# A change to a kernel

A Trainium2 kernel in raw Bass. Each change is traced through the code before it is run; then its result is given, and at the end why.

## The inputs

From the reference program:

~~~python
kernel_name = 'mk_flamingo_gated_d1_seqx_r8_84c938'
~~~

The reference program's inputs, by name, type and shape:

~~~text
x: float32 [32, 128, 128]
ctx_1024: float32 [32, 128, 128]
g_xattn: float32 [1]
g_ffn: float32 [1]
L0_xattn_W_qkv: float32 [128, 384]
L0_xattn_b_qkv: float32 [384]
L0_xattn_W_out: float32 [128, 128]
L0_xattn_b_out: float32 [128]
L0_ffn_Wg: float32 [128, 8]
L0_ffn_W1: float32 [8, 128, 512]
L0_ffn_b1: float32 [8, 512]
L0_ffn_W2: float32 [8, 512, 128]
L0_ffn_b2: float32 [8, 128]
~~~

## The kernel

This version passes the check below. Parts that the changes do not touch are left out, as marked.

~~~python
import struct
from contextlib import ExitStack
import concourse.bass as bass
from concourse import mybir
F32 = mybir.dt.float32
BF16 = mybir.dt.bfloat16
U32 = mybir.dt.uint32
ALU = mybir.AluOpType
ACT = mybir.ActivationFunctionType
AX = mybir.AxisListType
P = 128
GB = 4
EPS = 1e-5
Q_PARTS = (0, 0, 0, 1, 1, 2)
K_PARTS = (0, 1, 2, 0, 1, 0)
REC = 2 * P + 2
ONES_B = struct.unpack("<f", struct.pack("<I", 0x3F803F80))[0]
def flamingo_kernel(nc, x, ctx_in, g_xattn, g_ffn, w_qkv, b_qkv, w_out, b_out, wg, w1, b1, w2, b2, consts, out):
    B, L, D = x.shape
    E, _, F = w1.shape
    T = B * L
    CAP = -(-T // E)
    HEADS = 16
    HD = D // HEADS
    HV = 32
    SCALE = float(HD) ** -0.5
    NG = B // GB
    GT = GB * L
    SLOTS = len(Q_PARTS)
    HALF = P // 2
    HH = HEADS // 2
    KR = HALF - 2
    FC = F // P
    ET = CAP // P
    NONE = 2 * T
    FIRST, LAST = -8, 4 * (NG - 1) + 11
    assert L == P and D == P and CAP == 4 * P and F == 4 * P and E == 8
    with ExitStack() as ctx:
        def sb(name, shape, dt=F32):
            return ctx.enter_context(nc.sbuf_tensor(name, shape, dt))
        def ps(name, banks=2):
            return ctx.enter_context(nc.psum_tensor(name, [P, banks, 512], F32))
        def sem(name):
            return ctx.enter_context(nc.semaphore(name))
        def sem2(name):
            return [sem(name + "0"), sem(name + "1")]
        rec_dram = nc.dram_tensor("rec_dram", (T, REC), F32).ap()
        S = ps("S")
        TS = ps("TS")
        O = ps("O", 1)
        M = ps("M", 1)
        X = ps("X")
        cst = sb("cst", [P, 2 * P + GB * E + B])
        ident = cst[:, 0:P]
        iota = cst[:, 2 * P:2 * P + GB * E].rearrange("p (k e) -> p k e", e=E)
        token_code = cst[:, 2 * P + GB * E:]
# ... lines 57 to 72 left out
        zeros = sb("zeros", [P, REC])
        fence_v = sb("fence_v", [P, 5])
        fence_p = sb("fence_p", [P, 1])
        x_sb = sb("x_sb", [P, B, D])
# ... lines 77 to 94 left out
        rl = sb("rl", [P, HEADS])
        on = [sb(f"on{i}", [P, D]) for i in range(2)]
        onT = [sb(f"onT{i}", [P, L]) for i in range(2)]
        st2 = sb("st2", [P, GB, 6])
        mv2 = sb("mv2", [P, GB, 2])
        rs2 = sb("rs2", [P, 2, GB])
        rec = [sb(f"rec{i}", [P, GB, REC]) for i in range(3)]
        xn2T = sb("xn2T", [P, GT])
        lgs = sb("lgs", [P, GB, E])
        lmax = sb("lmax", [P, GB])
        ldif = sb("ldif", [P, GB, E])
        lexp = sb("lexp", [P, GB, E])
        lsum = sb("lsum", [P, GB])
# ... lines 108 to 110 left out
        seen = sb("seen", [P, E], BF16)
        seen_g = sb("seen_g", [P, E])
        at_e = sb("at_e", [P, GB, E])
        loc = sb("loc", [P, GB])
        over = sb("over", [P, GB])
        base = sb("base", [P, GB])
        slot = [sb(f"slot{i}", [P, GB], U32) for i in range(3)]
        w1s = [sb(f"w1s{i}", [P, F]) for i in range(2)]
        w2s = [sb(f"w2s{i}", [P, FC, D]) for i in range(2)]
        b1_all = sb("b1_all", [P, E, FC])
        b2_all = sb("b2_all", [P, E, D])
        b1_act = [sb(f"b1_act{i}", [P, 1, FC]) for i in range(2)]
        b1_dve = [sb(f"b1_dve{i}", [P, 1, FC]) for i in range(2)]
# ... lines 124 to 128 left out
        yb = sb("yb", [P, CAP])
        gate2 = [sb(f"gate2_{i}", [P, ET]) for i in range(2)]
        tok = [sb(f"tok{i}", [P, ET], U32) for i in range(2)]
        fin = [sb(f"fin{i}", [P, ET, D]) for i in range(2)]
        s_cst, s_wqkv, s_bias, s_late = sem("s_cst"), sem("s_wqkv"), sem("s_bias"), sem("s_late")
        s_zero, s_vset, s_tanh, s_pset, s_gain = sem("s_zero"), sem("s_vset"), sem("s_tanh"), sem("s_pset"), sem("s_gain")
        x_in = [sem(f"x_in{i}") for i in range(4)]
        c_in, m_in = sem2("c_in"), sem2("m_in")
        q_in, k_in = [sem(f"q_in{i}") for i in range(3)], [sem(f"k_in{i}") for i in range(3)]
        x1_out = [sem(f"x1_out{i}") for i in range(3)]
        sent = [sem(f"sent{i}") for i in range(3)]
        p_cT, p_xT, p_q, p_k, p_v = sem("p_cT"), sem("p_xT"), sem("p_q"), sem("p_k"), sem("p_v")
        g_zero = sem("g_zero")
        g_vals, a_pad, v_pad, g_pad = sem("g_vals"), sem("a_pad"), sem("v_pad"), sem("g_pad")
        p_back, a_O = sem("p_back"), sem("a_O")
        p_S, p_m, p_T, p_O, p_oT, p_at = sem("p_S"), sem("p_m"), sem("p_T"), sem("p_O"), sem("p_oT"), sem("p_at")
        p_nT, p_lg, p_pos = sem("p_nT"), sem("p_lg"), sem("p_pos")
# ... lines 146 to 149 left out
        v_rl, v_on, v_x1, v_st2, v_mv2, g_xn2 = sem("v_rl"), sem("v_on"), sem("v_x1"), sem("v_st2"), sem("v_mv2"), sem("g_xn2")
        v_lg, v_ldif, v_route, v_mask, v_pos, v_place, v_slot = (sem("v_lg"), sem("v_ldif"), sem("v_route"), sem("v_mask"),
                                                                sem("v_pos"), sem("v_place"), sem("v_slot"))
        g_e1, g_rs1, g_e2, g_rs2, g_xb, q_split, k_split = (sem("g_e1"), sem("g_rs1"), sem("g_e2"), sem("g_rs2"), sem("g_xb"),
                                                           sem("q_split"), sem("k_split"))
# ... lines 155 to 161 left out
        x_v = x.rearrange("b p d -> p b d")
        out_v = out.rearrange("b p d -> p b d")
# ... lines 164 to 166 left out
        def is_batch(n):
            return 0 <= n < B
        def is_group(g):
            return 0 <= g < NG
        BATCH_TASKS = ("m", "at", "back", "oT")
        def x_tasks(c):
            j, g = c % GB, c // GB
            first = {1: ("v", g), 2: ("cT", g + 2), 3: ("k", g + 2)}.get(j)
            third = {2: ("lg", g - 2), 3: ("pos", g - 2)}.get(j)
            if g + 2 == 0:
                first, third = (first, ("k", 0)) if j == 2 else (None if j == 3 else first, third)
            second = {1: ("nT", g - 2), 2: ("xT", g + 2), 3: ("q", g + 2)}.get(j)
            bank0 = [("at", c - 5), second]
            bank1 = [first, third]
            bank2 = [("m", c - 1), ("back", c - 4), ("oT", c - 4)]
            ok = lambda t: t is not None and (is_batch(t[1]) if t[0] in BATCH_TASKS else is_group(t[1]))
            return [[t for t in bank if ok(t)] for bank in (bank0, bank1, bank2)]
        before = {}
# ... lines 185 to 195 left out
        o_out = O[:, 0, 0:2 * L]
        def bank_free(eng, name, idx):
            t = before[(name, idx)]
            if t is not None:
                eng.wait_ge(emptied[t[0]], t[1] + 1)
        def split(eng, ops, side, H):
            p = H % 2
            eng.wait_ge((a_q, a_k)[side], H + 1)
            if H >= 1:
                eng.wait_ge((q_split, k_split)[side], H)
            first = parts[side][p][:, 0, :]
            ops.tensor_tensor(rest[side][:], full[side][:], first, ALU.subtract)
            ops.tensor_tensor(parts[side][p][:, 1, :], full[side][:], first, ALU.subtract).then_inc((q_rest, k_rest)[side], 1)
            eng.wait_ge((q_rest, k_rest)[side], H + 1)
            ops.tensor_tensor(parts[side][p][:, 2, :], rest[side][:], parts[side][p][:, 1, :],
                              ALU.subtract).then_inc((q_split, k_split)[side], 1)
        ZEROED = 8
        def zeros_sent(p):
            return 16 * len(range(p, ZEROED, 3))
        def run_steps(step_fn):
            for c in range(FIRST, LAST + 1):
                step_fn(c)
        block = ctx.enter_context(nc.Block())
        @block.sync
        def _(sp):
            sp.dma_start(x_sb[:, 0:GB, :], x_v[:, 0:GB, :]).then_inc(x_in[0], 16)
            sp.dma_start(c_sb[0][:], ctx_v[:, 0:GB, :]).then_inc(c_in[0], 16)
            sp.dma_start(cst[:], consts).then_inc(s_cst, 16)
            sp.dma_start(wqkv[:], w_qkv).then_inc(s_wqkv, 16)
            for i in range(2):
                for a in range(2):
                    at = i * D + a * HALF
                    sp.dma_start(bqk[a * HALF:(a + 1) * HALF, i:i + 1],
                                 b_qkv[at:at + HALF].rearrange("(h d o) -> d h o", d=HD, o=1),
                                 allow_slow_non_contiguous=True).then_inc(s_bias, 16)
            sp.dma_start(gains[:, 0:1], g_xattn.rearrange("(a n) -> a n", a=1).broadcast_to([P, 1])).then_inc(s_gain, 16)
            sp.dma_start(gains[:, 1:2], g_ffn.rearrange("(a n) -> a n", a=1).broadcast_to([P, 1])).then_inc(s_gain, 16)
            def load_w1(e):
                sp.dma_start(w1s[e % 2][:], w1[e]).then_inc(w1_in[e % 2], 16)
            def load_w2(e):
                sp.dma_start(w2s[e % 2][:], w2[e].rearrange("(f p) n -> p f n", p=P)).then_inc(w2_in[e % 2], 16)
            def late_loads():
                sp.dma_start(x_sb[:, GB:2 * GB, :], x_v[:, GB:2 * GB, :]).then_inc(x_in[1], 16)
                sp.dma_start(bv[:], b_qkv[2 * D:3 * D].rearrange("(a n) -> a n", a=1).broadcast_to([P, D])).then_inc(s_late, 16)
                sp.dma_start(bout[:], b_out.rearrange("(a n) -> a n", a=1).broadcast_to([P, D])).then_inc(s_late, 16)
                sp.dma_start(wout[:], w_out).then_inc(s_late, 16)
                sp.dma_start(wg_sb[:], wg).then_inc(s_late, 16)
            pieces = ([("k", s) for part in range(3) for s in range(SLOTS) if K_PARTS[s] == part] +
                      [("q", s) for s in range(SLOTS)])
            def pack(H, lo, hi):
# ... lines 246 to 254 left out
                for i in range(lo, hi):
                    side, s = pieces[i]
                    part = (K_PARTS if side == "k" else Q_PARTS)[s]
                    if i % SLOTS == 0:
                        sp.wait_ge(a_k if side == "k" else a_q, H + 1)
                    elif part == 1:
                        sp.wait_ge(k_rest if side == "k" else q_rest, H + 1)
                    elif part == 2:
                        sp.wait_ge(k_split if side == "k" else q_split, H + 1)
                    dst = (kp if side == "k" else qp)[H % 3][s:P:HD, :, :]
                    src = parts[side == "k"][H % 2][:, part, :]
                    sp.dma_start(dst, src).then_inc((k_in if side == "k" else q_in)[H % 3], 16)
            def step(c):
                j, g = c % GB, c // GB
                loads, stores = j == 0 and is_group(g + 2), j == 0 and is_group(g - 2)
                if is_batch(c - 1):
                    n, p = c - 1, (c - 1) % 2
                    G = n // GB
# ... lines 273 to 279 left out
                            pack(0, 0, 2 * SLOTS)
                    elif j < 3:
                        pack(g + 1, 4 * j, 4 * j + 4)
                if stores:
                    sp.wait_ge(v_x1, GB * (g - 2) + GB)
                    sl = bass.ds((g - 2) * GB, GB)
                    sp.dma_start(out_v[:, sl, :], rec[(g - 2) % 3][:, :, D:2 * D]).then_inc(x1_out[(g - 2) % 3], 16)
                if loads and g + 2 >= 1:
                    if g + 2 >= 2:
                        sp.wait_ge(p_cT, g + 1)
                    sp.dma_start(c_sb[g % 2][:], ctx_v[:, bass.ds((g + 2) * GB, GB), :]).then_inc(c_in[g % 2], 16)
                if c == -8:
                    late_loads()
                if c == -2:
                    sp.dma_start(x_sb[:, 2 * GB:3 * GB, :], x_v[:, 2 * GB:3 * GB, :]).then_inc(x_in[2], 16)
                if c == 0:
                    sp.dma_start(x_sb[:, 3 * GB:, :], x_v[:, 3 * GB:, :]).then_inc(x_in[3], 16)
                if c == B + 2:
                    for e in range(2):
                        load_w1(e)
                        load_w2(e)
                    sp.dma_start(b1_all[:], b1.rearrange("e (f p) -> p e f", p=P),
                                 allow_slow_non_contiguous=True).then_inc(b12_in, 16)
                    sp.dma_start(b2_all[:], b2.rearrange("(a e) n -> a (e n)", a=1).broadcast_to([P, E * D])).then_inc(b12_in, 16)
            run_steps(step)
            def load_xe(e):
                sp.dma_start(xe[e % 2][:], rec_v[e][:, :, 0:D]).then_inc(xe_in[e % 2], 16)
            def load_xr(e):
                sp.dma_start(xr[e % 2][:], rec_v[e][:, :, D:REC]).then_inc(xr_in[e % 2], 16)
            for p in range(3):
                sp.wait_ge(sent[p], zeros_sent(p) + 16 * GB * len(range(p, NG, 3)))
            for e in range(2):
                load_xe(e)
            for e in range(2):
                load_xr(e)
            sp.wait_ge(p_eT, 1)
            load_xe(2)
# ... lines 317 to 320 left out
                    sp.wait_ge(p_eT, e)
                    load_xe(e + 1)
                sp.wait_ge(p_Y, e - 1)
                load_w2(e)
                sp.wait_ge(v_fin, e - 1)
                load_xr(e)
            for p in range(3):
                sp.wait_ge(x1_out[p], 16 * len(range(p, NG, 3)))
            for p in range(2):
                sp.wait_ge(fin_out[p], 16 * ET * (E // 2))
        @block.tensor
        def _(pe):
            def group_task(name, idx):
                bank_free(pe, name, idx)
                if name == "cT":
                    pe.wait_ge(c_in[idx % 2], 16 * (idx // 2) + 16)
                    if idx == 0:
                        pe.wait_ge(s_cst, 16)
# ... lines 339 to 341 left out
                elif name == "xT":
                    pe.wait_ge(a_xn, idx + 1)
                    for k in range(GB):
                        mm = nc.tensor.transpose(X[:, 0, k * L:(k + 1) * L], xn[:, k, :], ident)
                    mm.then_inc(p_xT, 1)
                elif name == "k":
                    pe.wait_ge(a_cT, idx + 1)
                    if idx == 0:
                        pe.wait_ge(s_vset, 1)
                    nc.tensor.matmul(X[:, 1, :], wk_dh[:], cT[idx % 2][:], start=True, stop=True).then_inc(p_k, 1)
                elif name == "q":
                    pe.wait_ge(a_xT, idx + 1)
                    nc.tensor.matmul(X[:, 0, :], wq_dh[:], xnT[:], start=True, stop=True).then_inc(p_q, 1)
                elif name == "v":
                    for k in range(GB):
                        mm = nc.tensor.matmul(X[:, 1, k * L:(k + 1) * L], cT[idx % 2][:, k * L:(k + 1) * L],
                                              wqkv[:, 2 * D:3 * D], start=True, stop=True)
                    mm.then_inc(p_v, 1)
                elif name == "nT":
                    pe.wait_ge(g_xn2, idx + 1)
                    for k in range(GB):
                        mm = nc.tensor.transpose(X[:, 0, k * L:(k + 1) * L], rec[idx % 3][:, k, 0:D], ident)
                    mm.then_inc(p_nT, 1)
                elif name == "lg":
                    pe.wait_ge(a_nT, idx + 1)
                    for k in range(GB):
                        mm = nc.tensor.matmul(X[:, 1, k * E:(k + 1) * E], xn2T[:, k * L:(k + 1) * L], wg_sb[:],
                                              start=True, stop=True)
                    mm.then_inc(p_lg, 1)
                elif name == "pos":
                    pe.wait_ge(v_mask, idx + 1)
                    for k in range(GB):
                        o = X[:, 1, k * E:(k + 1) * E]
# ... lines 375 to 420 left out
            def step(c):
# ... lines 422 to 431 left out
                if is_batch(c - 1):
                    bank_free(pe, "m", c - 1)
                    pe.wait_ge(v_red, 4 * c)
                    nc.tensor.transpose(m_out, negm[(c - 1) % 2][:], ident).then_inc(p_m, 1)
                for t in at_q[0]:
                    group_task(t[0], t[1])
                if is_batch(c - 5):
                    bank_free(pe, "at", c - 5)
                    pe.wait_ge(a_oT, c - 4)
                    nc.tensor.matmul(X[:, 0, 0:D], onT[(c - 5) % 2][:], wout_g[:], start=True, stop=True).then_inc(p_at, 1)
                if is_batch(c - 3):
                    values(c - 3, 0, 0)
# ... lines 444 to 468 left out
            def turn(e):
                pe.wait_ge(xe_in[e % 2], 16 * (e // 2) + 16)
                if e >= 2:
                    pe.wait_ge(a_eT, e - 1)
                for t in range(ET):
                    mm = nc.tensor.transpose(S[:, e % 2, t * P:(t + 1) * P], xe[e % 2][:, t, 0:D], ident)
                mm.then_inc(p_eT, 1)
            def hidden(e):
                pe.wait_ge(a_eT, e + 1)
                pe.wait_ge(w1_in[e % 2], 16 * (e // 2) + 16)
                for f in range(FC):
                    if e >= 1:
                        pe.wait_ge(a_H if f % 2 == 0 else v_H, 2 * (e - 1) + f // 2 + 1)
                    bank = (TS[:, 0, :], O[:, 0, :], TS[:, 1, :], M[:, 0, :])[f]
                    nc.tensor.matmul(bank, w1s[e % 2][:, f * P:(f + 1) * P], xeT[e % 2][:], start=True, stop=True).then_inc(p_H, 1)
            def outputs(e):
                pe.wait_ge(a_H, 2 * e + 2)
                pe.wait_ge(v_H, 2 * e + 2)
                pe.wait_ge(w2_in[e % 2], 16 * (e // 2) + 16)
                if e >= 2:
                    pe.wait_ge(v_yb, e - 1)
                for t in range(ET):
                    for f in range(FC):
                        mm = nc.tensor.matmul(X[:, e % 2, t * P:(t + 1) * P], hid[e % 2][:, f, t * P:(t + 1) * P],
                                              w2s[e % 2][:, f, :], start=(f == 0), stop=(f == FC - 1))
                mm.then_inc(p_Y, 1)
# ... lines 495 to 508 left out
        def _(act):
            def proj(side, H):
                act.wait_ge((p_q, p_k)[side], H + 1)
                if H >= 1:
                    act.wait_ge((q_split, k_split)[side], H)
                bias = bq_s[:, 0:1] if side == 0 else bqk[:, 1:2]
                nc.scalar.activation(full[side][:], X[:, side, :], ACT.Identity, bias=bias,
                                     scale=(SCALE, 1.0)[side]).then_inc((a_qf, a_kf)[side], 1)
            def first_part(side, H):
                act.wait_ge((a_qf, a_kf)[side], H + 1)
                if H >= 2:
                    act.wait_ge((q_in, k_in)[side][(H - 2) % 3], 16 * SLOTS * ((H - 2) // 3 + 1))
                nc.scalar.activation(parts[side][H % 2][:, 0, :], full[side][:], ACT.Copy).then_inc((a_q, a_k)[side], 1)
            def normed1(H, ks):
                if ks[0] == 0:
                    act.wait_ge(v_nm, H + 1)
                    if H >= 1:
                        act.wait_ge(p_xT, H)
                for k in ks:
                    row = x_sb[:, bass.ds(H * GB + k, 1), :].rearrange("p o d -> p (o d)")
                    mm = nc.scalar.activation(xn[:, k, :], row, ACT.Identity, bias=nm1[:, k:k + 1], scale=rs1[:, 1, k:k + 1])
                return mm
            def exps(n, u, a):
                if n >= 2 and u == 0 and a == 0:
                    act.wait_ge(p_O, n - 1)
                act.wait_ge(p_T, 2 * (2 * n + u) + a + 1)
                first = (2 * a + u) * 4 * L
                nc.scalar.activation(prob[n % 2][:, first:first + 4 * L], TS[:, a, :], ACT.Exp).then_inc(a_exp, 1)
            def step(c):
# ... lines 538 to 554 left out
                if j == (2 if g + 2 else 1) and is_group(g + 2):
                    H = g + 2
# ... lines 557 to 576 left out
                if j == 2 and is_group(g + 2):
                    H = g + 2
                    act.wait_ge(p_xT, H + 1)
                    if H >= 1:
                        act.wait_ge(p_q, H)
                    nc.scalar.activation(xnT[:], X[:, 0, :], ACT.Copy).then_inc(a_xT, 1)
                if j == 3 and is_group(g + 2):
                    proj(0, g + 2)
                if j == 1 and is_group(g - 2):
                    G = g - 2
                    act.wait_ge(p_nT, G + 1)
                    nc.scalar.activation(xn2T[:], X[:, 0, :], ACT.Copy).then_inc(a_nT, 1)
                if j == 3 and is_group(g + 2) and g + 2 != 0:
                    first_part(1, g + 2)
                if j == 3 and is_group(g + 2):
                    first_part(0, g + 2)
# ... lines 593 to 596 left out
                        act.wait_ge(p_at, n - 1)
                    nc.scalar.activation(onT[n % 2][:], oT_out, ACT.Copy).then_inc(a_oT, 1)
                if j == 1 and g + 2 == 0:
                    normed1(0, (0, 1, 2, 3)).then_inc(a_xn, 1)
                elif j == 1 and is_group(g + 2):
                    normed1(g + 2, (0, 1))
                if j == 2 and is_group(g - 2):
                    G = g - 2
                    act.wait_ge(v_ldif, G + 1)
                    nc.scalar.activation(lexp[:], ldif[:], ACT.Exp).then_inc(a_lexp, 1)
            nc.scalar.memzero(qp[0][:]).then_inc(a_pad, 1)
            run_steps(step)
            def expert(e):
                p = e % 2
# ... lines 611 to 621 left out
            def load_b1(e):
                nc.scalar.activation(b1_act[e % 2][:], b1_all[:, bass.ds(e, 1), :], ACT.Copy)
# ... lines 624 to 628 left out
        def _(dve):
            V = nc.vector
            def fence(i):
                return V.tensor_tensor(fence_v[:, i:i + 1], ident[:, 0:1], ident[:, 0:1], ALU.mult)
            def top(n, u):
                if n >= 2 and u == 0:
                    dve.wait_ge(p_m, n - 1)
                for a in range(2):
                    dve.wait_ge(p_S, 2 * (2 * n + u) + a + 1)
                    first = a * HH + 4 * u
                    V.tensor_reduce(negm[n % 2][:, first:first + 4], S[:, a, :].rearrange("p (h k) -> p h k", k=L),
                                    AX.X, ALU.max, negate=True).then_inc(v_red, 1)
            def lower_part(n):
                dve.wait_ge(a_m, n + 1)
                V.tensor_tensor(mrow[n % 2][:, 1, :], m_out, mrow[n % 2][:, 0, :], ALU.subtract).then_inc(v_m, 1)
            def normalise(n):
                o = back_out.rearrange("p (h a v) -> p a h v", a=2, v=HV // 2)
                dve.wait_ge(p_back, n + 1)
                if n >= 1:
                    dve.wait_ge(v_on, n)
                V.reciprocal(rl[:].rearrange("p (a h) -> p a h", a=2), o[:, :, :, HD]).then_inc(v_rl, 1)
                dve.wait_ge(v_rl, n + 1)
                if n >= 2:
                    dve.wait_ge(p_oT, n - 1)
                for a in range(2):
                    mm = V.tensor_tensor(on[n % 2][:, a * HALF:(a + 1) * HALF].rearrange("p (h d) -> p h d", d=HD),
                                         o[:, a, :, 0:HD],
                                         rl[:, a * HH:(a + 1) * HH].unsqueeze(2).broadcast_to([P, HH, HD]), ALU.mult)
                mm.then_inc(v_on, 1)
            def residual(n):
                dve.wait_ge(p_at, n + 1)
                dve.wait_ge(g_xb, n // GB + 1)
                G, row1 = n // GB, rec[n // GB % 3][:, n % GB, D:2 * D]
                if n % GB == 0 and G >= 3:
                    dve.wait_ge(sent[G % 3], zeros_sent(G % 3) + 16 * GB * (G // 3))
                    dve.wait_ge(x1_out[G % 3], 16 * (G // 3))
                row = x_sb[:, bass.ds(n, 1), :].rearrange("p o d -> p (o d)")
                V.tensor_tensor(row1, X[:, 0, 0:D], row, ALU.add).then_inc(v_x1, 1)
                dve.wait_ge(v_x1, n + 1)
                V.bn_stats(st2[:, n % GB, :], row1).then_inc(v_st2, 1)
            def moments2(G):
                dve.wait_ge(v_st2, GB * G + GB)
                fence(1)
                for k in range(GB):
                    mm = V.bn_aggr(mv2[:, k, :], st2[:, k, :])
                mm.then_inc(v_mv2, 1)
            def moments1(H):
                if H >= 1:
                    dve.wait_ge(a_xn, H)
                else:
                    dve.wait_ge(x_in[0], 16)
                if H in (1, 2, 3):
                    dve.wait_ge(x_in[H], 16)
                fence(2)
                for k in range(GB):
                    row = x_sb[:, bass.ds(H * GB + k, 1), :].rearrange("p o d -> p (o d)")
                    mm = V.bn_stats(st1[:, k, :], row)
                mm.then_inc(v_st1, 1)
            def gathered1(H):
                dve.wait_ge(v_st1, H + 1)
                fence(4)
                for k in range(GB):
                    mm = V.bn_aggr(mv1[:, k, :], st1[:, k, :])
                mm.then_inc(v_mv1, 1)
            def offset1(H):
                dve.wait_ge(g_rs1, H + 1)
                V.scalar_tensor_tensor(nm1[:], mv1[:, :, 0], -1.0, rs1[:, 1, :], ALU.mult, ALU.mult).then_inc(v_nm, 1)
            def value_rows(G):
                dve.wait_ge(p_v, G + 1)
                if G == 0:
                    dve.wait_ge(g_vals, 4)
                if G >= 2:
                    dve.wait_ge(p_O, GB * (G - 2) + GB)
                for a in range(2):
                    to = vals[G % 2][:, :, a * HH:(a + 1) * HH, a * (HV // 2):a * (HV // 2) + HD]
                    val = X[:, 1, :].rearrange("p (k h d) -> p k h d", k=GB, d=HD)[:, :, a * HH:(a + 1) * HH, :]
                    bias = bv[:, a * HALF:(a + 1) * HALF].rearrange("p (h d) -> p h d", d=HD)
                    mm = V.tensor_tensor(to, val, bias.unsqueeze(1).broadcast_to([P, GB, HH, HD]), ALU.add)
                mm.then_inc(v_v, 1)
            ROUTE = 4
            def route(G):
                def done(i):
                    dve.wait_ge(v_route, ROUTE * G + i)
                dve.wait_ge(v_lg, G + 1)
                V.tensor_reduce(lmax[:], lgs[:], AX.X, ALU.max).then_inc(v_route, 1)
                V.tensor_reduce(seen_g[:], mask[:].rearrange("p k e -> p e k"), AX.X, ALU.add)
                done(1)
                V.tensor_tensor(cand[:], lgs[:], lmax[:].unsqueeze(2).broadcast_to([P, GB, E]), ALU.is_lt).then_inc(v_route, 1)
                V.tensor_tensor(ldif[:], lgs[:], lmax[:].unsqueeze(2).broadcast_to([P, GB, E]), ALU.subtract).then_inc(v_ldif, 1)
                done(2)
                V.scalar_tensor_tensor(cand[:], cand[:], float(E), iota, ALU.mult, ALU.add).then_inc(v_route, 1)
                V.tensor_tensor(seen[:], seen[:], seen_g[:], ALU.add)
                done(3)
                V.tensor_reduce(choice[:], cand[:], AX.X, ALU.min).then_inc(v_route, 1)
                done(4)
                V.tensor_tensor(mask[:], iota, choice[:].unsqueeze(2).broadcast_to([P, GB, E]), ALU.is_equal).then_inc(v_mask, 1)
            PLACE = 2
            def logits(G):
                dve.wait_ge(p_lg, G + 1)
                if G >= 1:
                    dve.wait_ge(v_slot, G)
                V.tensor_copy(lgs[:].rearrange("p k e -> p (k e)"), X[:, 1, 0:GB * E]).then_inc(v_lg, 1)
            def positions(G):
                dve.wait_ge(p_pos, G + 1)
                V.tensor_tensor(at_e[:].rearrange("p k e -> p (k e)"), X[:, 1, 0:GB * E],
                                mask[:].rearrange("p k e -> p (k e)"), ALU.mult).then_inc(v_pos, 1)
            def place(G):
                def done(i):
                    dve.wait_ge(v_place, PLACE * G + i)
                dve.wait_ge(v_pos, G + 1)
                dve.wait_ge(a_lexp, G + 1)
                V.tensor_reduce(loc[:], at_e[:], AX.X, ALU.add)
                V.tensor_reduce(lsum[:], lexp[:], AX.X, ALU.add).then_inc(v_place, 1)
                V.tensor_copy(rec[G % 3][:, :, 2 * D + 1], token_code[:, bass.ds(G * GB, GB)])
                done(1)
                V.tensor_scalar(over[:], loc[:], float(CAP), float(NONE), ALU.is_ge, ALU.mult)
                V.scalar_tensor_tensor(base[:], choice[:], float(CAP), loc[:], ALU.mult, ALU.add).then_inc(v_place, 1)
                V.reciprocal(rec[G % 3][:, :, 2 * D], lsum[:])
                done(2)
                V.tensor_tensor(slot[G % 3][:], base[:], over[:], ALU.add).then_inc(v_slot, 1)
            def ones_in(i):
                V.memset(kp[i][:].rearrange("p h n -> p (h n)").bitcast(F32), ONES_B).then_inc(v_pad, 1)
            def weights():
                dve.wait_ge(s_wqkv, 16)
                V.tensor_copy(wk_dh[:].rearrange("p (a d h) -> p a d h", a=2, d=HD),
                              wqkv[:, D:2 * D].rearrange("p (a h d) -> p a d h", a=2, d=HD))
                V.tensor_copy(wq_dh[:].rearrange("p (a d h) -> p a d h", a=2, d=HD),
                              wqkv[:, 0:D].rearrange("p (a h d) -> p a d h", a=2, d=HD)).then_inc(s_vset, 1)
            def step(c):
# ... lines 758 to 764 left out
                if is_batch(c - 5):
                    residual(c - 5)
                if is_batch(c - 4):
                    normalise(c - 4)
                if j == 0 and is_group(g - 2):
                    moments2(g - 2)
                if j == 1 and is_group(g + 2):
                    gathered1(g + 2)
                if c == -7:
                    weights()
                if is_batch(c):
                    top(c, 1)
                if j == 2 and is_group(g - 2):
                    logits(g - 2)
                if j == 3 and is_group(g - 2):
                    positions(g - 2)
                if j == 2 and is_group(g - 2):
                    route(g - 2)
                if j == 3 and is_group(g - 2):
                    place(g - 2)
                if c == -6:
                    split(dve, V, 1, 0)
                if c == -5:
                    split(dve, V, 0, 0)
                if j == 0 and is_group(g + 2):
                    moments1(g + 2)
                if j == 1 and is_group(g + 2):
                    offset1(g + 2)
                if c == -7:
                    dve.wait_ge(s_bias, 64)
                    V.tensor_scalar(bq_s[:], bqk[:, 0:1], SCALE, None, ALU.mult).then_inc(s_vset, 1)
                    ones_in(1)
            ones_in(0)
# ... lines 798 to 810 left out
            def relus(e):
                p = e % 2
                for f in (1, 3):
                    dve.wait_ge(p_H, 4 * e + f + 1)
                    if e >= 2 and f == 1:
                        dve.wait_ge(p_Y, e - 1)
                    if f == 1 and e < E - 1:
                        if e >= 1:
                            dve.wait_ge(v_H, 2 * e)
                        load_b1(e + 1)
                    V.tensor_scalar(hid[p][:, f, :], (O if f == 1 else M)[:, 0, :], b1_dve[p][:, 0, f:f + 1], 0.0, ALU.add, ALU.max).then_inc(v_H, 1)
            def load_b1(e):
                return V.tensor_copy(b1_dve[e % 2][:], b1_all[:, bass.ds(e, 1), :])
            def finish(e):
# ... lines 825 to 828 left out
                V.tensor_scalar(gate2[p][:], xr[p][:, :, D], tg[:, 1:2], None, ALU.mult).then_inc(v_gate2, 1)
                V.tensor_scalar(tok[p][:], xr[p][:, :, D + 1], -1.0, float(NONE), ALU.mult, ALU.add).then_inc(v_tok, 1)
                dve.wait_ge(p_Y, e + 1)
                if e >= 1:
                    dve.wait_ge(v_fin, e)
                V.tensor_tensor(yb[:].rearrange("p (t n) -> p t n", n=D), X[:, p, :].rearrange("p (t n) -> p t n", n=D),
                                b2_all[:, bass.ds(e, 1), :].broadcast_to([P, ET, D]), ALU.add).then_inc(v_yb, 1)
                dve.wait_ge(v_yb, e + 1)
                for t in range(ET):
# ... lines 838 to 849 left out
        def _(pool):
            G_ = nc.gpsimd
            def fence():
                return G_.tensor_tensor(fence_p[:], pool_c[:, 0, 0:1], pool_c[:, 0, 0:1], ALU.add).then_inc(g_fence, 1)
            def root(H, mv, rs, ready, e):
                pool.wait_ge(ready, H + 1)
                G_.tensor_tensor(rs[:, 0, :], mv[:, :, 1], pool_c[:, 0, :], ALU.add).then_inc(e, 1)
                pool.wait_ge(e, H + 1)
                return G_.tensor_tensor(rs[:, 1, :], rs[:, 0, :], pool_c[:, 1, :], ALU.pow)
            def norm2(G):
                to, spread = rec[G % 3][:, :, 0:D], [P, GB, D]
                root(G, mv2, rs2, v_mv2, g_e2)
                G_.tensor_tensor(to, rec[G % 3][:, :, D:2 * D], mv2[:, :, 0:1].broadcast_to(spread), ALU.subtract).then_inc(g_rs2, 1)
                pool.wait_ge(g_rs2, G + 1)
                G_.tensor_tensor(to, to, rs2[:, 1, :].unsqueeze(2).broadcast_to(spread), ALU.mult).then_inc(g_xn2, 1)
            def scatter(G):
                p = G % 3
                if G == 0:
                    for q in range(3):
                        pool.wait_ge(sent[q], zeros_sent(q))
                pool.wait_ge(v_slot, G + 1)
                if G == NG - 1:
                    pool.wait_ge(g_fence, NG - 1)
                fence()
                for k in range(GB):
                    G_.indirect_dma_start(rec_dram, bass.IndirectOffsetOnAxis(slot[p][:, k:k + 1], 0), rec[p][:, k, :], None,
                                          bounds_check=T - 1, oob_is_err=False).then_inc(sent[p], 16)
            def step(c):
                j, g = c % GB, c // GB
                if j == 0 and is_group(g - 2):
                    norm2(g - 2)
                if j == 0 and g - 3 == NG - 2:
                    scatter(NG - 2)
                if j == 1 and is_group(g + 2):
                    root(g + 2, mv1, rs1, v_mv1, g_e1).then_inc(g_rs1, 1)
                if c == -7:
                    for i in (1, 2):
                        G_.memset(qp[i][:].rearrange("p h n -> p (h n)").bitcast(F32), 0.0).then_inc(g_pad, 1)
                for i in ((c - 1,) if 0 <= c - 1 < ZEROED else ()):
                    zero_records(i)
                if j == 1 and is_group(g + 1) and g + 1 != 0:
                    split(pool, G_, 0, g + 1)
                if j == 2 and is_group(g + 1):
                    H = g + 1
                    pool.wait_ge(a_xn, H + 1)
                    if H <= 0:
                        pool.wait_ge(s_vset, 3)
                    rows = x_sb[:, bass.ds(H * GB, GB), :]
                    G_.tensor_tensor(rows, rows, bout_g[:].unsqueeze(1).broadcast_to([P, GB, D]), ALU.add).then_inc(g_xb, 1)
                if j == 3 and is_group(g + 2) and g + 2 != 0:
                    split(pool, G_, 1, g + 2)
                if j == 3 and is_group(g - 2) and g - 2 != NG - 2:
                    scatter(g - 2)
            def zero_records(i):
                pool.dma_start(rec_dram[i * (T // ZEROED):(i + 1) * (T // ZEROED), :].rearrange("(p a) c -> p a c", p=P),
                               zeros[:].unsqueeze(1).broadcast_to([P, T // P // ZEROED, REC])).then_inc(sent[i % 3], 16)
            G_.memset(pool_c[:, 0, :], EPS)
            G_.memset(pool_c[:, 1, :], -0.5).then_inc(s_pset, 1)
            G_.memset(zeros[:], 0.0).then_inc(s_zero, 1)
            pool.wait_ge(s_zero, 1)
            for i in range(2):
                G_.memset(vals[i][:], 0.0).then_inc(g_zero, 1)
            pool.wait_ge(g_zero, 2)
            for i in range(2):
                for a in range(2):
                    one = a * (HV // 2) + HD
                    G_.memset(vals[i][:, :, a * HH:(a + 1) * HH, one:one + 1], 1.0).then_inc(g_vals, 1)
            pool.wait_ge(s_pset, 1)
            run_steps(step)
            def rows_out(e):
                p = e % 2
                pool.wait_ge(v_fin, e + 1)
                pool.wait_ge(v_tok, e + 1)
                pool.wait_ge(g_fence, NG + e)
                fence()
                for t in range(ET):
                    G_.indirect_dma_start(out_rows, bass.IndirectOffsetOnAxis(tok[p][:, t:t + 1], 0), fin[p][:, t, :], None,
                                          bounds_check=T - 1, oob_is_err=False).then_inc(fin_out[p], 16)
            for p in range(3):
                pool.wait_ge(x1_out[p], 16 * len(range(p, NG, 3)))
            for e in range(E):
                rows_out(e)
_INS = ['x', 'ctx_1024', 'g_xattn', 'g_ffn', 'L0_xattn_W_qkv', 'L0_xattn_b_qkv', 'L0_xattn_W_out', 'L0_xattn_b_out',
        'L0_ffn_Wg', 'L0_ffn_W1', 'L0_ffn_b1', 'L0_ffn_W2', 'L0_ffn_b2']
def kernel(**inputs):
    import numpy as _np
# ... lines 936 to 940 left out
    for name in _INS:
        a = _np.ascontiguousarray(inputs[name])
        arrays[f"in_{name}_dram"] = a
        args.append(nc.dram_tensor(f"in_{name}_dram", a.shape, _mybir.dt.from_np(a.dtype), kind="ExternalInput").ap())
    n_b, n_e, n_k = inputs['x'].shape[0], inputs['L0_ffn_Wg'].shape[1], GB
    tokens = _np.arange(n_b * P, dtype=_np.float32).reshape(n_b, P).T
    consts = _np.concatenate([_np.eye(P), _np.triu(_np.ones((P, P)), 1),
                              _np.tile(_np.arange(n_e), (P, n_k)), 2 * n_b * P - tokens], axis=1).astype(_np.float32)
    arrays["in_consts_dram"] = consts
    args.append(nc.dram_tensor("in_consts_dram", consts.shape, _mybir.dt.float32, kind="ExternalInput").ap())
    shape = tuple(inputs['x'].shape)
    args.append(nc.dram_tensor("out_0_dram", shape, _mybir.dt.float32, kind="ExternalOutput").ap())
# ... lines 953 to 956 left out
~~~

## The check

Each version is built for the chip and then run in the instruction-level simulator with its race detector on. The run must end, and the outputs must be finite and agree with the reference within bounds. A version can fail by a data race, a semaphore race, a deadlock, NaN or inf, wrong values, a read of memory that it has not written, or a refusal by the build. The simulator fills memory that was never written with NaN and refuses most reads of bytes that still belong to an earlier tile.

## Change 1, to the kernel above

~~~diff
--- before.py
+++ after.py
@@ -33,7 +33,8 @@
     FC = F // P
     ET = CAP // P
     NONE = 2 * T
-    FIRST, LAST = -8, 4 * (NG - 1) + 11
+    FIRST, LAST = -8, 4 * (NG + 2) + 3
+    RB = 4
     assert L == P and D == P and CAP == 4 * P and F == 4 * P and E == 8
     with ExitStack() as ctx:
         def sb(name, shape, dt=F32):
@@ -98,7 +99,7 @@
         st2 = sb("st2", [P, GB, 6])
         mv2 = sb("mv2", [P, GB, 2])
         rs2 = sb("rs2", [P, 2, GB])
-        rec = [sb(f"rec{i}", [P, GB, REC]) for i in range(3)]
+        rec = [sb(f"rec{i}", [P, GB, REC]) for i in range(RB)]
         xn2T = sb("xn2T", [P, GT])
         lgs = sb("lgs", [P, GB, E])
         lmax = sb("lmax", [P, GB])
@@ -114,7 +115,7 @@
         loc = sb("loc", [P, GB])
         over = sb("over", [P, GB])
         base = sb("base", [P, GB])
-        slot = [sb(f"slot{i}", [P, GB], U32) for i in range(3)]
+        slot = [sb(f"slot{i}", [P, GB], U32) for i in range(RB)]
         w1s = [sb(f"w1s{i}", [P, F]) for i in range(2)]
         w2s = [sb(f"w2s{i}", [P, FC, D]) for i in range(2)]
         b1_all = sb("b1_all", [P, E, FC])
@@ -132,11 +133,11 @@
         fin = [sb(f"fin{i}", [P, ET, D]) for i in range(2)]
         s_cst, s_wqkv, s_bias, s_late = sem("s_cst"), sem("s_wqkv"), sem("s_bias"), sem("s_late")
         s_zero, s_vset, s_tanh, s_pset, s_gain = sem("s_zero"), sem("s_vset"), sem("s_tanh"), sem("s_pset"), sem("s_gain")
-        x_in = [sem(f"x_in{i}") for i in range(4)]
+        x_in = [sem(f"x_in{i}") for i in range(NG)]
         c_in, m_in = sem2("c_in"), sem2("m_in")
         q_in, k_in = [sem(f"q_in{i}") for i in range(3)], [sem(f"k_in{i}") for i in range(3)]
-        x1_out = [sem(f"x1_out{i}") for i in range(3)]
-        sent = [sem(f"sent{i}") for i in range(3)]
+        x1_out = [sem(f"x1_out{i}") for i in range(RB)]
+        sent = [sem(f"sent{i}") for i in range(RB)]
         p_cT, p_xT, p_q, p_k, p_v = sem("p_cT"), sem("p_xT"), sem("p_q"), sem("p_k"), sem("p_v")
         g_zero = sem("g_zero")
         g_vals, a_pad, v_pad, g_pad = sem("g_vals"), sem("a_pad"), sem("v_pad"), sem("g_pad")
@@ -172,10 +173,10 @@
         def x_tasks(c):
             j, g = c % GB, c // GB
             first = {1: ("v", g), 2: ("cT", g + 2), 3: ("k", g + 2)}.get(j)
-            third = {2: ("lg", g - 2), 3: ("pos", g - 2)}.get(j)
+            third = {1: ("lg", g - 3), 2: ("pos", g - 3)}.get(j)
             if g + 2 == 0:
                 first, third = (first, ("k", 0)) if j == 2 else (None if j == 3 else first, third)
-            second = {1: ("nT", g - 2), 2: ("xT", g + 2), 3: ("q", g + 2)}.get(j)
+            second = {0: ("nT", g - 3), 2: ("xT", g + 2), 3: ("q", g + 2)}.get(j)
             bank0 = [("at", c - 5), second]
             bank1 = [first, third]
             bank2 = [("m", c - 1), ("back", c - 4), ("oT", c - 4)]
@@ -211,7 +212,7 @@
                               ALU.subtract).then_inc((q_split, k_split)[side], 1)
         ZEROED = 8
         def zeros_sent(p):
-            return 16 * len(range(p, ZEROED, 3))
+            return 16 * len(range(p, ZEROED, RB))
         def run_steps(step_fn):
             for c in range(FIRST, LAST + 1):
                 step_fn(c)
@@ -283,17 +284,16 @@
                 if stores:
                     sp.wait_ge(v_x1, GB * (g - 2) + GB)
                     sl = bass.ds((g - 2) * GB, GB)
-                    sp.dma_start(out_v[:, sl, :], rec[(g - 2) % 3][:, :, D:2 * D]).then_inc(x1_out[(g - 2) % 3], 16)
+                    sp.dma_start(out_v[:, sl, :], rec[(g - 2) % RB][:, :, D:2 * D]).then_inc(x1_out[(g - 2) % RB], 16)
                 if loads and g + 2 >= 1:
                     if g + 2 >= 2:
                         sp.wait_ge(p_cT, g + 1)
                     sp.dma_start(c_sb[g % 2][:], ctx_v[:, bass.ds((g + 2) * GB, GB), :]).then_inc(c_in[g % 2], 16)
                 if c == -8:
                     late_loads()
-                if c == -2:
-                    sp.dma_start(x_sb[:, 2 * GB:3 * GB, :], x_v[:, 2 * GB:3 * GB, :]).then_inc(x_in[2], 16)
-                if c == 0:
-                    sp.dma_start(x_sb[:, 3 * GB:, :], x_v[:, 3 * GB:, :]).then_inc(x_in[3], 16)
+                if j == 2 and 2 <= g + 3 < NG:
+                    rows = slice((g + 3) * GB, (g + 4) * GB)
+                    sp.dma_start(x_sb[:, rows, :], x_v[:, rows, :]).then_inc(x_in[g + 3], 16)
                 if c == B + 2:
                     for e in range(2):
                         load_w1(e)
@@ -306,8 +306,8 @@
                 sp.dma_start(xe[e % 2][:], rec_v[e][:, :, 0:D]).then_inc(xe_in[e % 2], 16)
             def load_xr(e):
                 sp.dma_start(xr[e % 2][:], rec_v[e][:, :, D:REC]).then_inc(xr_in[e % 2], 16)
-            for p in range(3):
-                sp.wait_ge(sent[p], zeros_sent(p) + 16 * GB * len(range(p, NG, 3)))
+            for p in range(RB):
+                sp.wait_ge(sent[p], zeros_sent(p) + 16 * GB * len(range(p, NG, RB)))
             for e in range(2):
                 load_xe(e)
             for e in range(2):
@@ -324,8 +324,8 @@
                 load_w2(e)
                 sp.wait_ge(v_fin, e - 1)
                 load_xr(e)
-            for p in range(3):
-                sp.wait_ge(x1_out[p], 16 * len(range(p, NG, 3)))
+            for p in range(RB):
+                sp.wait_ge(x1_out[p], 16 * len(range(p, NG, RB)))
             for p in range(2):
                 sp.wait_ge(fin_out[p], 16 * ET * (E // 2))
         @block.tensor
@@ -360,7 +360,7 @@
                 elif name == "nT":
                     pe.wait_ge(g_xn2, idx + 1)
                     for k in range(GB):
-                        mm = nc.tensor.transpose(X[:, 0, k * L:(k + 1) * L], rec[idx % 3][:, k, 0:D], ident)
+                        mm = nc.tensor.transpose(X[:, 0, k * L:(k + 1) * L], rec[idx % RB][:, k, 0:D], ident)
                     mm.then_inc(p_nT, 1)
                 elif name == "lg":
                     pe.wait_ge(a_nT, idx + 1)
@@ -582,8 +582,8 @@
                     nc.scalar.activation(xnT[:], X[:, 0, :], ACT.Copy).then_inc(a_xT, 1)
                 if j == 3 and is_group(g + 2):
                     proj(0, g + 2)
-                if j == 1 and is_group(g - 2):
-                    G = g - 2
+                if j == 0 and is_group(g - 3):
+                    G = g - 3
                     act.wait_ge(p_nT, G + 1)
                     nc.scalar.activation(xn2T[:], X[:, 0, :], ACT.Copy).then_inc(a_nT, 1)
                 if j == 3 and is_group(g + 2) and g + 2 != 0:
@@ -600,8 +600,8 @@
                     normed1(0, (0, 1, 2, 3)).then_inc(a_xn, 1)
                 elif j == 1 and is_group(g + 2):
                     normed1(g + 2, (0, 1))
-                if j == 2 and is_group(g - 2):
-                    G = g - 2
+                if j == 1 and is_group(g - 3):
+                    G = g - 3
                     act.wait_ge(v_ldif, G + 1)
                     nc.scalar.activation(lexp[:], ldif[:], ACT.Exp).then_inc(a_lexp, 1)
             nc.scalar.memzero(qp[0][:]).then_inc(a_pad, 1)
@@ -658,10 +658,10 @@
             def residual(n):
                 dve.wait_ge(p_at, n + 1)
                 dve.wait_ge(g_xb, n // GB + 1)
-                G, row1 = n // GB, rec[n // GB % 3][:, n % GB, D:2 * D]
-                if n % GB == 0 and G >= 3:
-                    dve.wait_ge(sent[G % 3], zeros_sent(G % 3) + 16 * GB * (G // 3))
-                    dve.wait_ge(x1_out[G % 3], 16 * (G // 3))
+                G, row1 = n // GB, rec[n // GB % RB][:, n % GB, D:2 * D]
+                if n % GB == 0 and G >= RB:
+                    dve.wait_ge(sent[G % RB], zeros_sent(G % RB) + 16 * GB * (G // RB))
+                    dve.wait_ge(x1_out[G % RB], 16 * (G // RB))
                 row = x_sb[:, bass.ds(n, 1), :].rearrange("p o d -> p (o d)")
                 V.tensor_tensor(row1, X[:, 0, 0:D], row, ALU.add).then_inc(v_x1, 1)
                 dve.wait_ge(v_x1, n + 1)
@@ -675,10 +675,7 @@
             def moments1(H):
                 if H >= 1:
                     dve.wait_ge(a_xn, H)
-                else:
-                    dve.wait_ge(x_in[0], 16)
-                if H in (1, 2, 3):
-                    dve.wait_ge(x_in[H], 16)
+                dve.wait_ge(x_in[H], 16)
                 fence(2)
                 for k in range(GB):
                     row = x_sb[:, bass.ds(H * GB + k, 1), :].rearrange("p o d -> p (o d)")
@@ -739,13 +736,13 @@
                 dve.wait_ge(a_lexp, G + 1)
                 V.tensor_reduce(loc[:], at_e[:], AX.X, ALU.add)
                 V.tensor_reduce(lsum[:], lexp[:], AX.X, ALU.add).then_inc(v_place, 1)
-                V.tensor_copy(rec[G % 3][:, :, 2 * D + 1], token_code[:, bass.ds(G * GB, GB)])
+                V.tensor_copy(rec[G % RB][:, :, 2 * D + 1], token_code[:, bass.ds(G * GB, GB)])
                 done(1)
                 V.tensor_scalar(over[:], loc[:], float(CAP), float(NONE), ALU.is_ge, ALU.mult)
                 V.scalar_tensor_tensor(base[:], choice[:], float(CAP), loc[:], ALU.mult, ALU.add).then_inc(v_place, 1)
-                V.reciprocal(rec[G % 3][:, :, 2 * D], lsum[:])
+                V.reciprocal(rec[G % RB][:, :, 2 * D], lsum[:])
                 done(2)
-                V.tensor_tensor(slot[G % 3][:], base[:], over[:], ALU.add).then_inc(v_slot, 1)
+                V.tensor_tensor(slot[G % RB][:], base[:], over[:], ALU.add).then_inc(v_slot, 1)
             def ones_in(i):
                 V.memset(kp[i][:].rearrange("p h n -> p (h n)").bitcast(F32), ONES_B).then_inc(v_pad, 1)
             def weights():
@@ -768,27 +765,28 @@
                     normalise(c - 4)
                 if j == 0 and is_group(g - 2):
                     moments2(g - 2)
-                if j == 1 and is_group(g + 2):
+                if j == 1 and is_group(g + 2) and g + 2 != 1:
                     gathered1(g + 2)
                 if c == -7:
                     weights()
                 if is_batch(c):
                     top(c, 1)
-                if j == 2 and is_group(g - 2):
-                    logits(g - 2)
-                if j == 3 and is_group(g - 2):
-                    positions(g - 2)
-                if j == 2 and is_group(g - 2):
-                    route(g - 2)
-                if j == 3 and is_group(g - 2):
-                    place(g - 2)
+                if j == 1 and is_group(g - 3):
+                    logits(g - 3)
+                    route(g - 3)
+                if j == 2 and is_group(g - 3):
+                    positions(g - 3)
+                    place(g - 3)
                 if c == -6:
                     split(dve, V, 1, 0)
+                    moments1(1)
                 if c == -5:
+                    gathered1(1)
                     split(dve, V, 0, 0)
-                if j == 0 and is_group(g + 2):
+                    offset1(1)
+                if j == 0 and is_group(g + 2) and g + 2 != 1:
                     moments1(g + 2)
-                if j == 1 and is_group(g + 2):
+                if j == 1 and is_group(g + 2) and g + 2 != 1:
                     offset1(g + 2)
                 if c == -7:
                     dve.wait_ge(s_bias, 64)
@@ -857,15 +855,15 @@
                 pool.wait_ge(e, H + 1)
                 return G_.tensor_tensor(rs[:, 1, :], rs[:, 0, :], pool_c[:, 1, :], ALU.pow)
             def norm2(G):
-                to, spread = rec[G % 3][:, :, 0:D], [P, GB, D]
+                to, spread = rec[G % RB][:, :, 0:D], [P, GB, D]
                 root(G, mv2, rs2, v_mv2, g_e2)
-                G_.tensor_tensor(to, rec[G % 3][:, :, D:2 * D], mv2[:, :, 0:1].broadcast_to(spread), ALU.subtract).then_inc(g_rs2, 1)
+                G_.tensor_tensor(to, rec[G % RB][:, :, D:2 * D], mv2[:, :, 0:1].broadcast_to(spread), ALU.subtract).then_inc(g_rs2, 1)
                 pool.wait_ge(g_rs2, G + 1)
                 G_.tensor_tensor(to, to, rs2[:, 1, :].unsqueeze(2).broadcast_to(spread), ALU.mult).then_inc(g_xn2, 1)
             def scatter(G):
-                p = G % 3
+                p = G % RB
                 if G == 0:
-                    for q in range(3):
+                    for q in range(RB):
                         pool.wait_ge(sent[q], zeros_sent(q))
                 pool.wait_ge(v_slot, G + 1)
                 if G == NG - 1:
@@ -878,8 +876,6 @@
                 j, g = c % GB, c // GB
                 if j == 0 and is_group(g - 2):
                     norm2(g - 2)
-                if j == 0 and g - 3 == NG - 2:
-                    scatter(NG - 2)
                 if j == 1 and is_group(g + 2):
                     root(g + 2, mv1, rs1, v_mv1, g_e1).then_inc(g_rs1, 1)
                 if c == -7:
@@ -898,11 +894,11 @@
                     G_.tensor_tensor(rows, rows, bout_g[:].unsqueeze(1).broadcast_to([P, GB, D]), ALU.add).then_inc(g_xb, 1)
                 if j == 3 and is_group(g + 2) and g + 2 != 0:
                     split(pool, G_, 1, g + 2)
-                if j == 3 and is_group(g - 2) and g - 2 != NG - 2:
-                    scatter(g - 2)
+                if j == 3 and is_group(g - 3):
+                    scatter(g - 3)
             def zero_records(i):
                 pool.dma_start(rec_dram[i * (T // ZEROED):(i + 1) * (T // ZEROED), :].rearrange("(p a) c -> p a c", p=P),
-                               zeros[:].unsqueeze(1).broadcast_to([P, T // P // ZEROED, REC])).then_inc(sent[i % 3], 16)
+                               zeros[:].unsqueeze(1).broadcast_to([P, T // P // ZEROED, REC])).then_inc(sent[i % RB], 16)
             G_.memset(pool_c[:, 0, :], EPS)
             G_.memset(pool_c[:, 1, :], -0.5).then_inc(s_pset, 1)
             G_.memset(zeros[:], 0.0).then_inc(s_zero, 1)
@@ -925,8 +921,8 @@
                 for t in range(ET):
                     G_.indirect_dma_start(out_rows, bass.IndirectOffsetOnAxis(tok[p][:, t:t + 1], 0), fin[p][:, t, :], None,
                                           bounds_check=T - 1, oob_is_err=False).then_inc(fin_out[p], 16)
-            for p in range(3):
-                pool.wait_ge(x1_out[p], 16 * len(range(p, NG, 3)))
+            for p in range(RB):
+                pool.wait_ge(x1_out[p], 16 * len(range(p, NG, RB)))
             for e in range(E):
                 rows_out(e)
 _INS = ['x', 'ctx_1024', 'g_xattn', 'g_ffn', 'L0_xattn_W_qkv', 'L0_xattn_b_qkv', 'L0_xattn_W_out', 'L0_xattn_b_out',
~~~

### Trace

1. Hunks in the diff's order.
   - `LAST` becomes `4 * (NG + 2) + 3`; `RB = 4` is new.
   - `rec`, `slot`, `x1_out` and `sent` go from 3 to `RB` copies; `x_in` has `NG` semaphores.
   - `x_tasks`: `nT` moves to j=0 of g-3 (bank X0); `lg` to j=1 and `pos` to j=2 of g-3 (bank X1).
   - `zeros_sent`, the SP stores and all final waits go modulo `RB`.
   - `x_sb` loads for groups 2 and up are issued one per group at j=2.
   - ACT: `xn2T` copy at j=0, `lexp` at j=1, both for g-3.
   - DVE: `residual` waits modulo `RB`; `moments1` waits `x_in[H]`; `logits`+`route` at j=1, `positions`+`place` at j=2 of g-3; the group 1 moments chain moves to c=-6 and c=-5.
   - Pool: `norm2` keeps j=0 of g-2; every `scatter` goes to j=3 of g-3; zero records go modulo `RB`.

2. Sizes. CAP = 512 and E = 8 give T = 4096, B = 32, NG = 8. `LAST` = 43; at c=43, g=10 and j=3, so `scatter(7)` is the last routing action. `nT(7)`, `lg(7)` and `pos(7)` fall at c=40, 41 and 42, so every group is handled. The extra `rec` costs 4·258·4 = 4128 bytes per partition and the extra `slot` 16; the space total cannot be formed from the printed lines.

3. Zero and scatter counts. `zeros_sent(p)` = 16·2 = 32 for each of p = 0..3. `residual` of group 4 waits `sent[0]` ≥ 32 + 64 = 96: two zero DMAs and the four DMAs of `scatter(0)`. `scatter(4)` cannot start before `v_slot` reaches 5, which lies after that wait on DVE. The final value is 32 + 128 = 160, the value SP waits for. Only full counts are waited for, which is what the Trainium skill's DMA page demands. These close.

4. Ring reuse. `scatter(G)` is at c = 4G+15; the first `residual` of G+4 is at c = 4G+21 and waits on both `sent` and `x1_out`. `slot[G % RB]` is rewritten by DVE after the same wait. Closed.

5. `fence_p` on Pool. `scatter(6)` at c=39 and `scatter(7)` at c=43 have no other Pool wait between them, but `pool.wait_ge(g_fence, NG - 1)` needs 7, the fences of scatters 0 to 6. Between scatters 5 (c=35) and 6 stands `norm2(7)` at c=36, with its wait on `g_e2`. Closed.

6. Early group 1 chain: can DVE's `offset1(1)` at c=-5 hang, given that Pool's `root(1)` stays at c=-3? Pool's steps c=-6 to -4 hold no wait, so `root(1)` is reached and waits only `v_mv1` ≥ 2, given by `gathered1(1)` ahead of it on DVE. `moments1(1)` waits `a_xn` ≥ 1, so ACT has finished `normed1(0)` before `rs1` and `nm1` are rewritten. `x_in[1]` comes from `late_loads` at c=-8. Closed.

7. `x_sb` loads: g=-1 gives group 2 at c=-2, g=0 group 3 at c=2, g=4 group 7 at c=18. `moments1` of those groups stands at c=0, 4 and 20, each behind `x_in[H]`. Closed.

8. `logits(g-3)` at j=1 needs `lg` behind `v(g)` in X1. The call site of `value_rows` is left out, so that order is not judged. Otherwise `route` to `pos` (`v_mask`), `positions` (`p_pos`) and `place` (`a_lexp`) keep their chain. `ldif` and `lexp` are reused behind `v_slot` and `a_lexp`.

9. Moving `logits` also moves the waits that travelled with it. `mv2` is a single buffer. DVE writes it in `moments2(G)`: `V.bn_aggr(mv2[:, k, :], st2[:, k, :])`. Pool reads it in `norm2(G)`, in `root` (`mv[:, :, 1]`) and in the subtract (`mv2[:, :, 0:1]`). `moments2` itself waits only `v_st2`, DVE's own semaphore. What keeps `moments2(G+1)` behind the reads of `norm2(G)`?

10. Before the change, `moments2(G+1)` stood at c = 4G+12 and `logits(G)` at c = 4G+10. `logits` waited `p_lg`, behind `a_nT`, `p_nT` and `g_xn2` ≥ G+1, so Pool's reads were over. Now `logits(G)` stands at c = 4G+13, one step after the write. That cover is gone.

11. Other cover, first trip: G=0, `moments2(1)` at c=12. DVE ran `offset1(4)` at c=9, waiting `g_rs1` ≥ 5, raised by a Pool instruction issued after `norm2(0)`. The GPSIMD page says each core starts its next instruction after its share of the previous one, and completion needs all cores, so those reads are finished. Such cover lasts while g+2 is a group, up to G=3. For G=4, Pool's `split(pool, G_, 0, 7)` at c=25 follows `norm2(4)` and feeds the scores which `top(28, ...)` needs, before `moments2(5)` acts on c=28 or shortly around it.

12. Last trip: G=6. `norm2(6)` stands at Pool c=32, started by `v_mv2` ≥ 7 from `moments2(6)`; `moments2(7)` stands at DVE c=36. After `norm2(6)`, Pool performs only `scatter(5)` at c=35: no root for a group beyond 7, no split, no `g_xb`. Among DVE's waits up to the write:
    - `logits(5)` at c=33 reaches back to `g_xn2` ≥ 6 only, which is `norm2(5)`.
    - `residual(28)` at c=33 waits `sent[3]`, that is `scatter(3)` of c=27, and `x1_out[3]` for group 3.
    - `g_xb` ≥ 8 was raised at Pool c=26.
    - `residual(31)` at c=36 waits `p_at` ≥ 32; that matmul waits `a_oT` ≥ 32 and bank X0's previous task.

13. Could `p_at` carry the order through `nT(6)`? At c=36, `bank0 = [("at", c - 5), second]` lists `at(31)` first and `nT(6)` second, so `nT(6)` follows in the bank. ACT's `a_oT` for batch 31 is raised at c=35, before ACT's wait on `p_nT` for group 6. `normalise(32)`, `top(36)` and `lower_part(35)` do not exist, since batches end at 31. No chain from `g_e2`/`g_rs2` of `norm2(6)` reaches DVE before `moments2(7)`; the first is `logits(6)` at c=37.

14. G=5 (`moments2(6)` at c=32) has `p_back` in front of it, whose place on the PE queue is left out; it may or may not be covered. G=6 is independent of that.

15. Weighing: nothing printed deadlocks, and counts agree. The one fault that stands is the write-after-read on `mv2` between DVE's `moments2(7)` and Pool's `norm2(6)`, left when `logits` slid past `moments2`. In time Pool would usually be done, yet no semaphore says so, and a race detector should report it whatever the values are. The forecast is a data race.

Verdict before the run: it fails with a data race (chance of passing: 8 in 100).

### Result

The version failed with a data race.

~~~text
RaceCondition: Single-core race (core 0)
WRITE(mv2) without proper synchronization with prior op READ(mv2) which is Pool instruction #131, but this WRITE is only synchronized with Pool instructions through #124.
Prior Instruction I-6032 :  PL TensorTensor wait:S[v_mv2]>=6 out=[dt.float32@rs2_set:[[8, 128], [1, 4]]] in=[dt.float32@mv2_set+1:[[8, 128], [2, 4]], dt.float32@pool_c_set:[[8, 128], [1, 4]]] op=AluOpType.add  update:S[g_e2]++1
Current Instruction I-5492 : DVE BNStatsAggregate out=[dt.float32@mv2_set:[[8, 128], [1, 2]]] in=[dt.float32@st2_set:[[24, 128], [1, 6]]] 
~~~

## Trying a fix

Step 9 found it; step 14's undecided pair fires first. `S[v_mv2]>=6` marks the `root` read in `norm2(5)`, Pool #131, so DVE's write is `moments2(6)`, synchronized only through #124. Waiting `g_xn2` in `moments2` covers every `mv2` reader and Pool's `rs2` reuse, keeping the new schedule.

~~~diff
--- before.py
+++ after.py
@@ -669,4 +669,6 @@
             def moments2(G):
                 dve.wait_ge(v_st2, GB * G + GB)
+                if G >= 1:
+                    dve.wait_ge(g_xn2, G)
                 fence(1)
                 for k in range(GB):
~~~

`g_xn2` reaches G with the last instruction of `norm2(G-1)`, behind both reads of `mv2`. Its next increment needs the `v_mv2` raised after this wait, so no count runs ahead. Pool reaches `norm2(G-1)` four steps before `moments2(G)`, needing only earlier DVE work, so a deadlock is unlikely. No space is added. The main risk is a second race in the last groups, behind left-out lines. Chance of passing: 84 in 100.

The patched version passed the check.

The run confirms that the simulator reports no race once `moments2` waits; it was not run on a chip. The patch cures the fault. It gives up letting `moments2(G)` overlap an unfinished `norm2(G-1)`, including the multiply, which does not read `mv2`. The forecast's "needing only earlier DVE work" is false: Pool's `split` also waits on ACT through `a_q` and `a_k`. Its caution about later races rested on left-out lines, and none showed.

## Why change 1 failed

The deciding rule, that engines are ordered only by semaphores, comes from the Trainium skill's architecture page.

Before the change, `logits(G)` ran at c = 4G+10, ahead of `moments2(G+1)` at 4G+12, and its wait on `p_lg` reached back to the end of Pool's reads. For G=5 the moved `logits(5)` comes at c=33, after the write at c=32, and Pool has no root or split in between through which to signal.

A chip can be harmed: a late Pool would normalise with the next group's statistics. How often is not run.

The trace in hindsight. The forecast before the run was right. Steps 9 and 10 decided it.

Step 6 is false: "waits only `v_mv1` ≥ 2". `root(g + 2, mv1, rs1, v_mv1, g_e1)` waits `v_mv1` ≥ 2, then `g_e1`; its conclusion stands. Step 5 is false: "have no other Pool wait between them". `scatter(7)` also has `pool.wait_ge(v_slot, G + 1)`; its conclusion stands too. Step 1 is false in "all final waits go modulo `RB`": SP's last waits on `fin_out` stay at two semaphores. Nothing rests on it.

Step 14 left G=5 open on unprinted lines, and the failing run shows it uncovered. Steps 12 and 15 instead named `moments2(7)` against `norm2(6)`, a later pair that no run shows failing; the patched version covers it with `g_xn2` ≥ 7. Step 13 partly rested on left-out ACT lines, step 11's G=4 cover on left-out scores. Step 8 left the X1 order unjudged; the patched version passed with it.

To carry over. When a stage is moved later, check each buffer whose next write had relied on that stage's wait, and trace the last groups too, where other engines' signals may have stopped.
